# A change to a kernel

A Trainium2 kernel in raw Bass. Each change is traced through the code before it is run; then its result is given, and at the end why.

## The inputs

From the reference program:

~~~python
kernel_name = 'mk_prb_d1_jaxref_r8_6bbae1'
~~~

The reference program's inputs, by name, type and shape:

~~~text
L0_attn_x: float32 [32, 256, 128]
L0_attn_Wq: float32 [128, 128]
L0_attn_Wk: float32 [128, 128]
L0_attn_Wv: float32 [128, 128]
L0_attn_Wo: float32 [128, 128]
L0_ffn_ln1_w: float32 [128]
L0_ffn_ln1_b: float32 [128]
L0_ffn_in_proj_w: float32 [384, 128]
L0_ffn_in_proj_b: float32 [384]
L0_ffn_out_proj_w: float32 [128, 128]
L0_ffn_out_proj_b: float32 [128]
L0_ffn_ln2_w: float32 [128]
L0_ffn_ln2_b: float32 [128]
L0_ffn_router_w: float32 [8, 128]
L0_ffn_w1: float32 [8, 128, 256]
L0_ffn_w2: float32 [8, 256, 128]
~~~

## The kernel

This version passes the check below. Parts that the changes do not touch are left out, as marked.

~~~python
from contextlib import ExitStack
import concourse.bass as bass
from concourse import mybir
F32 = mybir.dt.float32
BF16 = mybir.dt.bfloat16
F16 = mybir.dt.float16
U32 = mybir.dt.uint32
I32 = mybir.dt.int32
ALU = mybir.AluOpType
ACT = mybir.ActivationFunctionType
AX = mybir.AxisListType
P = 128
NB, NS, E = 32, 256, 128
# ... lines 14 to 34 left out
ACT_AT = dict(shift1=0, copy_out=2, v=3, normalise=5, shift0=6, merged=7, x=7, features=9, output=14)
PE_PV = (6, 11, 15, 2)
TILES = 4
QUAD = 4
SEQ = 32
GPOS = TILES * QUAD
GROUPS = NS // GPOS
# ... lines 42 to 66 left out
def rest_steps(eng, step, first=0):
    for b in range(first, 3):
# ... lines 69 to 76 left out
def leading(b, p, h):
    prev, cur, nxt, prep, norm = present(b)
    if h + LEAD < H:
        return nxt, b + 1, 1 - p, h + LEAD
    return prep, b + 2, p, h + LEAD - H
def group_present(g):
    if not isinstance(g, int):
        return (True,) * 5
    return tuple(0 <= g + d < GROUPS for d in range(-1, 4))
def run_groups(eng, step):
# ... lines 87 to 91 left out
    for g in range(11, GROUPS + 1):
# ... lines 93 to 101 left out
def attention_and_experts_kernel(nc, x, Wq, Wk, Wv, Wo, ln1_w, ln1_b, in_w_t, in_b, out_w_t, out_b,
                                 ln2_w, ln2_b, router_t, w1, w2, out):
    ctx = ExitStack()
    with ctx:
        def sb(name, shape, dt=F32):
            return ctx.enter_context(nc.sbuf_tensor(name, shape, dt))
        def sem(name):
            return ctx.enter_context(nc.semaphore(name))
# ... lines 110 to 114 left out
        bank = [ctx.enter_context(nc.psum_tensor(f"bank{i}", [P, 512], F32)) for i in range(8)]
        row_scores = bank[0:3]
        col_scores = bank[3:5]
        pv_bank = bank[5]
        misc = bank[6:8]
        quad_scores, seq_bank, head_bank, tail_bank = bank[0:4], bank[4:6], bank[6], bank[7]
        turn_bank, up_bank, down_bank = misc, bank[3:5], bank[0:2]
# ... lines 122 to 127 left out
        norm = sb("norm", [P, 2])
# ... lines 129 to 284 left out
        s_feat = sem("s_feat")
# ... lines 286 to 330 left out
        s_sdiff = [sem(f"s_sdiff{k}") for k in range(QUAD)]
# ... lines 332 to 335 left out
        s_a_ps = sem("s_a_ps")
        s_a = sem("s_a")
        s_pj_ps = sem("s_pj_ps")
        s_xattn = sem("s_xattn")
        s_var2 = sem("s_var2")
        s_rstd2 = sem("s_rstd2")
        s_h2s = sem("s_h2s")
        s_h2_ps = sem("s_h2_ps")
        s_h2 = sem("s_h2")
        s_lg_ps = sem("s_lg_ps")
        s_top = sem("s_top")
        s_le = sem("s_le")
        s_pick = sem("s_pick")
        s_rank = sem("s_rank")
        s_spot = sem("s_spot")
        s_dup = sem("s_dup")
        s_scat = [sem(f"s_scat{p}") for p in range(2)]
        s_placed = [sem(f"s_placed{p}") for p in range(2)]
        s_acc = sem("s_acc")
        s_accd = [sem(f"s_accd{p}") for p in range(2)]
        s_blank = sem("s_blank")
        s_padded = sem("s_padded")
        s_table = sem("s_table")
        s_bx = [sem(f"s_bx{k}") for k in range(XBUFS)]
        s_turn_ps = sem("s_turn_ps")
        s_turned = sem("s_turned")
        s_up = sem("s_up")
        s_mid = sem("s_mid")
        s_down = sem("s_down")
# ... lines 365 to 371 stand in the diff
            own = Own()
            pool.memset(minus_half[:], -0.5).then_inc(s_pool, 1)
            pool.wait_ge(s_pool, own.next())
            pool.memset(epsilon[:], EPS).then_inc(s_pool, 1)
            pool.wait_ge(s_pool, own.next())
            pool.memset(halves[:], 0.5).then_inc(s_pool, 1)
            pool.wait_ge(s_pool, own.next())
            pool.memset(ones[:], 1.0).then_inc(s_ident, 1)
            pool.memset(ident[:], 0.0).then_inc(s_pool, 1)
            pool.wait_ge(s_pool, own.next())
            pool.affine_select(out=ident[:], in_=ident[:], compare_op=ALU.not_equal, fill=1.0,
                               base=0, pattern=[[-1, P]], channel_multiplier=1).then_inc(s_pool, 1)
            pool.wait_ge(s_pool, own.next())
            pool.tensor_copy(identh[:], ident[:]).then_inc(s_ident, 1)
            def attention_scales():
                pool.wait_ge(s_norm, 1)
                pool.tensor_tensor(root[:], norm[:], halves[:], ALU.pow)
                pool.tensor_tensor(unroot[:], norm[:], minus_half[:, 0:2], ALU.pow).then_inc(s_root, 1)
                pool.wait_ge(s_gain, 1)
                pool.tensor_tensor(gain_root[:], gain[:], minus_half[:, 0:1], ALU.pow)
                pool.tensor_tensor(var_scale[:], exp_scale[:], halves[:, 0:1], ALU.pow).then_inc(s_gain_root, 1)
            def scale_x(n):
                pool.wait_ge(s_var, n + 1)
                if positive(n):
                    pool.wait_ge(s_xn, n)
                pool.tensor_tensor(rstd[:], var_x[:], minus_half[:, 0:ST], ALU.pow).then_inc(s_pool, 1)
                pool.wait_ge(s_pool, own.next())
                pool.tensor_tensor(centre[:], minus_mean[:], rstd[:], ALU.mult).then_inc(s_rstd, 1)
            def features_squares(n):
                pool.wait_ge(s_feat, n + 1)
                if positive(n - 1):
                    pool.wait_ge(s_half_ps[1], n - 1)
                if isinstance(n, int) and n == 0:
                    pool.wait_ge(s_zeroed, 1)
                eight = feat[:].rearrange(flat)[:, :, 0:D]
                pool.tensor_tensor(sq[:].rearrange(flat), eight, eight, ALU.mult).then_inc(s_pool, 1)
                pool.wait_ge(s_pool, own.next())
                pool.tensor_tensor(sq[:, :, :, 0:4], sq[:, :, :, 0:4], sq[:, :, :, 4:8],
                                   ALU.add).then_inc(s_pool, 1)
                pool.wait_ge(s_pool, own.next())
                pool.tensor_tensor(sq[:, :, :, 0:2], sq[:, :, :, 0:2], sq[:, :, :, 2:4],
                                   ALU.add).then_inc(s_pool, 1)
                pool.wait_ge(s_pool, own.next())
                pool.tensor_tensor(sq[:, :, :, 0], sq[:, :, :, 0], sq[:, :, :, 1], ALU.add).then_inc(s_pool, 1)
                pool.wait_ge(s_pool, own.next())
            def features_high(p):
                pool.tensor_scalar(feat[:, :, :, D], sq[:, :, :, 0], var_scale[:, 0:1], None,
                                   ALU.mult).then_inc(s_pool, 1)
                pool.wait_ge(s_pool, own.next())
                pool.tensor_copy(parts[p][:, :, 0:FEAT], feat[:].rearrange(flat)).then_inc(s_pool, 1)
                pool.wait_ge(s_pool, own.next())
            def features_low(p):
                for a in range(2):
                    pool.tensor_copy(slots[p][:, a, :, 1 + a, :], slots[p][:, a, :, 0, :])
                for a in range(2):
                    ins = pool.tensor_tensor(slots[p][:, a, :, 2 - a, :], feat[:, a], slots[p][:, a, :, 0, :],
                                             ALU.subtract)
                ins.then_inc(s_stack, 1)
# ... lines 430 to 452 left out
                    pool.tensor_tensor(spare[:], epsilon[0:1, 0:1], epsilon[0:1, 0:1], ALU.add).then_inc(s_pool, 1)
                    pool.wait_ge(s_pool, own.next())
                for t in range(TILES):
                    j = t * TOPK + k
                    pool.indirect_dma_start(token_rows, bass.IndirectOffsetOnAxis(spots[p][:, j:j + 1], 0),
                                            rows[p][:, k, t, :].bitcast(U32), None).then_inc(s_scat[p], 16)
            def add_x(n, r):
                p = r % 2
                pool.wait_ge(s_xattn, n + 1)
                pool.wait_ge(s_xg[r], landed(n, r))
                if positive(n * 32 - 32 * p):
                    pool.wait_ge(s_accd[p], n * 32 - 32 * p)
                pool.tensor_tensor(acc[p][:], x1[:], xg[r][:], ALU.add).then_inc(s_acc, 1)
            def group_step(g, r):
                p = r % 2
                late, tail, head, norm, ahead = group_present(g)
                own.count = 0
                pool.sem_clear(s_pool)
                if isinstance(g, int) and g == -3:
                    masks()
                if isinstance(g, int) and g == -1:
                    attention_scales()
                if isinstance(g, int) and g == GROUPS - 2:
                    scale_x(0)
                if tail:
                    scales2(g)
                if late:
                    scatter(g - 1, 1 - p, 1)
                if isinstance(g, int) and g == GROUPS - 2:
# ... lines 482 to 493 stand in the diff
            def gather_ready(n, p):
                if isinstance(n, int) and n == 0:
                    for k in range(YBUFS):
                        pool.wait_ge(s_yd[k], 16 * ((BLOCKS - k + YBUFS - 1) // YBUFS))
                pool.wait_ge(s_placein[p], n * 16 + (32 - 16 * p))
                if positive(n - 1):
                    pool.wait_ge(s_pr_ps, n - 1)
                pool.tensor_tensor(spare[:], epsilon[0:1, 0:1], epsilon[0:1, 0:1], ALU.add).then_inc(s_pool, 1)
                pool.wait_ge(s_pool, own.next())
            def gather(p, k, st):
                pool.indirect_dma_start(ysel[p][:, k, st, :].bitcast(U32), None, expert_out,
                                        bass.IndirectOffsetOnAxis(place[p][:, st, k:k + 1], 0)
                                        ).then_inc(s_sel[p], 16)
            def add_selected(n, p):
                pool.wait_ge(s_sel[p], n * 32 + (64 - 32 * p))
                pool.tensor_tensor(ysel[p][:, 0], ysel[p][:, 0], ysel[p][:, 1], ALU.add).then_inc(s_ysum, 1)
            def store_blocks():
                pool.wait_ge(s_table, 1)
                for i in range(BLOCKS):
                    if i < FULL:
                        at = pool.value_load(table[0:1, 0, i:i + 1], min_val=0, max_val=XROWS - BLK)
                    else:
                        at = pool.value_load(tail_at[0:1, i - FULL:i - FULL + 1], min_val=0, max_val=XROWS - BLK)
                    if i == FULL:
                        for k in range(YBUFS):
                            pool.wait_ge(s_yd[k], 16 * ((FULL - k + YBUFS - 1) // YBUFS))
                    pool.wait_ge(s_y, i + 1)
                    pool.dma_start(expert_out[bass.ds(at, BLK), :].rearrange("(s p) e -> p s e", p=P),
                                   y_sb[i % YBUFS][:].bitcast(U32)).then_inc(s_yd[i % YBUFS], 16)
            def step(b, p):
# ... lines 524 to 552 stand in the diff
                pool.memset(below[:], 1.0)
                pool.memset(head_mask[:], 1.0).then_inc(s_pool, 1)
                pool.wait_ge(s_pool, own.next())
                pool.affine_select(out=below[:], in_=below[:], compare_op=ALU.is_ge, fill=0.0,
                                   base=-1, pattern=[[1, P]], channel_multiplier=-1)
                pool.affine_select(out=head_mask[:], in_=head_mask[:], compare_op=ALU.is_ge, fill=0.0,
                                   base=0, pattern=[[-D, H]], channel_multiplier=1).then_inc(s_pool, 1)
                pool.wait_ge(s_pool, own.next())
                pool.affine_select(out=head_mask[:], in_=head_mask[:], compare_op=ALU.is_ge, fill=0.0,
                                   base=D - 1, pattern=[[D, H]], channel_multiplier=-1).then_inc(s_pool, 1)
                pool.wait_ge(s_pool, own.next())
                pool.memset(seq_eye[0:SEQ], 0.0).then_inc(s_pool, 1)
                pool.wait_ge(s_pool, own.next())
                pool.affine_select(out=seq_eye[0:SEQ], in_=seq_eye[0:SEQ], compare_op=ALU.not_equal, fill=1.0,
                                   base=0, pattern=[[0, QUAD], [-1, SEQ]], channel_multiplier=1).then_inc(s_pool, 1)
                pool.wait_ge(s_pool, own.next())
                pool.memset(causal[0:SEQ], 0.0).then_inc(s_pool, 1)
                pool.wait_ge(s_pool, own.next())
                pool.affine_select(out=causal[0:SEQ], in_=causal[0:SEQ], compare_op=ALU.is_ge, fill=MASKED,
                                   base=0, pattern=[[0, H], [-1, SEQ]], channel_multiplier=1).then_inc(s_pool, 1)
                pool.wait_ge(s_pool, own.next())
                for e in range(NE):
                    pool.memset(index8[:, :, e:e + 1], float(e))
                for e in range(NE):
                    ins = pool.memset(expert_at[:, e:e + 1], float(e * CAP))
                ins.then_inc(s_ident, 1)
            def clear_values():
                pool.memset(Vexp[:], 0.0).then_inc(s_pool, 1)
                pool.wait_ge(s_pool, own.next())
                for q in range(QUAD):
# ... lines 583 to 592 stand in the diff
        def _(pe):
            def mm(o, l, r, start=True, stop=True):
                return pe.matmul(o, l, r, start=start, stop=stop, skip_group_check=True)
            def half16(m):
                return misc[m][:].bitcast(F16)
            def xn_transposes(n, p):
                pe.wait_ge(s_xn, n + 1)
# ... lines 600 to 606 stand in the diff
            def project_qk(n, p):
                pe.wait_ge(s_xt, n + 1)
                if isinstance(n, int) and n == 0:
                    pe.wait_ge(s_wqk, 1)
                out = x_bank(n)[:].rearrange("p (a s e) -> p s a e", a=2, s=ST)
                for st in range(ST):
                    ins = mm(out[:, st], xnT[p][:, st * P:(st + 1) * P], wqk[:].rearrange("p a h d -> p a (h d)"))
                ins.then_inc(s_qk_ps, 1)
            def project_v(n, p):
                for st in range(ST):
                    ins = mm(misc[1][:, st * P:(st + 1) * P], xnT[p][:, st * P:(st + 1) * P], wv[:])
                ins.then_inc(s_v_ps, 1)
            def stack_transposes(n, p, k):
                m = half16(0).rearrange("p (a g s t) -> p a g s t", a=2, g=HALF, s=ST)
                if k == 0:
                    pe.wait_ge(s_stack, n + 1)
                    if isinstance(n, int) and n == 0:
                        pe.wait_ge(s_zeroed, 1)
                for a in range(2):
                    for g in range(HALF):
                        for st in range(ST):
                            h = TILE_ROWS * (HALF * k + g)
                            ins = pe.transpose(m[:, a, g, st], stack[p][:, a, st, h:h + TILE_ROWS, :].rearrange(
                                "p h k -> p (h k)"), identh[:])
                ins.then_inc(s_half_ps[k], 1)
            def head_rows(h):
                return slice(ROWS * (h % TILE_ROWS), ROWS * (h % TILE_ROWS + 1)), h // TILE_ROWS
            def row_ready(n, i):
                if i % 8 == 0:
                    pe.wait_ge(s_half[i // 8], n + 1)
# ... lines 637 to 671 left out
            def out_transposes(b):
                pe.wait_ge(s_ot, b + 1)
                for u in range(2):
                    for st in range(ST):
                        c = (st * 2 + u) * P
                        ins = pe.transpose(misc[0][:, c:c + P], oT[:, u, st * P:(st + 1) * P], ident[:])
                ins.then_inc(s_on_ps, 1)
            def merge_transposes(b):
                pe.wait_ge(s_on, b + 1)
                for st in range(ST):
                    ins = pe.transpose(misc[0][:, st * P:(st + 1) * P],
                                       o_nat[:, st].rearrange("p h d -> p (h d)"), ident[:])
                ins.then_inc(s_oa_ps, 1)
            def project_out(b, p):
# ... lines 686 to 690 left out
                for st in range(ST):
                    to = misc[0][:, st * P:(st + 1) * P]
# ... lines 693 to 724 left out
            def causal_scores(n):
                for k in range(2):
                    pe.wait_ge(s_kexp[k], n + 1)
                for r in range(QUAD):
                    if positive(n):
                        pe.wait_ge(s_sdiff[r], n)
# ... lines 731 to 768 left out
                    ins = pe.transpose(tail_bank[:, q * P:(q + 1) * P], so_nat[:, q].rearrange("p h d -> p (h d)"),
                                       ident[:])
                ins.then_inc(s_a_ps, 1)
            def causal_out(n):
                pe.wait_ge(s_a, n + 1)
                for t in range(TILES):
                    mm(tail_bank[:, t * P:(t + 1) * P], aT[:, t].rearrange("p n s -> p (n s)"), out_wT[:], stop=False)
                    ins = mm(tail_bank[:, t * P:(t + 1) * P], ident[:], ob_row[:], start=False)
                ins.then_inc(s_pj_ps, 1)
            def h2_transposes(n, p):
                pe.wait_ge(s_h2s, n + 1)
                for t in range(TILES):
                    ins = pe.transpose(tail_bank[:, t * P:(t + 1) * P], rows[p][:, 0, t, 0:E], ident[:])
                ins.then_inc(s_h2_ps, 1)
            def router_logits(n):
                pe.wait_ge(s_h2, n + 1)
                for t in range(TILES):
                    ins = mm(tail_bank[:, t * NE:(t + 1) * NE], hn2T[:, t * P:(t + 1) * P], router[:])
                ins.then_inc(s_lg_ps, 1)
            def ranks(n):
                pe.wait_ge(s_pick, n + 1)
                mm(tail_bank[:, 0:(COLS + 1) * NE], below[:], pick[:].rearrange("p j e -> p (j e)"), stop=False)
                for j in range(COLS):
                    ins = mm(tail_bank[:, (j + 1) * NE:(COLS + 1) * NE].rearrange("p (j e) -> p j e", e=NE), onesb[:],
                             pick[:, j:j + 1, :].broadcast_to([P, COLS - j, NE]), start=False, stop=(j == COLS - 1))
                ins.then_inc(s_rank, 1)
            def group_step(g, r):
                p = r % 2
                late, tail, head, norm, ahead = group_present(g)
                if head:
# ... lines 799 to 804 stand in the diff
                    causal_pv(g)
                if late:
                    ranks(g - 1)
                if head:
                    causal_scores(g + 1)
                if tail:
                    merged_transposes(g)
                if head:
                    causal_v(g + 1)
                if tail:
                    causal_out(g)
                    if isinstance(g, int) and g == 0:
                        expert_biases()
                    keep_warm(g, 4)
# ... lines 819 to 825 stand in the diff
                    keep_warm(g, 4)
                if norm:
# ... lines 828 to 840 stand in the diff
                            row_pass(0, 0, i, st)
            def keep_warm(g, times):
                if isinstance(g, int) and g == 0:
                    return
                for i in range(times):
                    mm(seq_bank[0][:], onesb[:], causal[:].rearrange("k h t -> k (h t)"))
            def weight_sums():
                pe.wait_ge(s_masks, 1)
                mm(tail_bank[:, 2 * E:3 * E], bv_wide[:], out_wT[:])
                pe.wait_ge(s_centred, 1)
                mm(tail_bank[:, 0:2 * E], ones[:], wqk_sq[:]).then_inc(s_norm_ps, 1)
            def expert_biases():
                pe.wait_ge(s_bvw, 1)
                mm(seq_bank[0][:, SPARE_AT:SPARE_AT + 1], ones[:], w1_max[:])
                for e in range(NE):
                    for c in range(FC):
                        j = SPARE_AT + 1 + e * FC + c
                        ins = mm(seq_bank[0][:, j:j + 1], w1_sb[:, e, c * P:(c + 1) * P], ln2b[:, 0:1])
                ins.then_inc(s_bv_ps, 1)
            def turn(i):
                pe.wait_ge(s_bx[i % XBUFS], 32 * (i // XBUFS + 1))
                if i >= 2:
                    pe.wait_ge(s_turned, i - 1)
                for st in range(SUBS):
                    ins = pe.transpose(turn_bank[i % 2][:, st * P:(st + 1) * P], xrow[i % XBUFS][:, st, 0:E], ident[:])
                ins.then_inc(s_turn_ps, 1)
            def expert_up(i):
                pe.wait_ge(s_turned, i + 1)
                w, x = wrow[i % XBUFS], turned[i % 2]
# ... lines 870 to 886 left out
            def blocks():
                pe.wait_ge(s_spot, GROUPS)
                pe.wait_ge(s_zeroed, 2)
                pe.wait_ge(s_half[0], 2)
                pe.wait_ge(s_feat, 3)
# ... lines 892 to 902 left out
            def step(b, p):
                prev, cur, nxt, prep, norm = present(b)
                for h in range(H):
                    if cur:
# ... lines 907 to 910 left out
                    for half in range(ST):
                        if cur:
# ... lines 913 to 915 left out
                    if h == PE_AT["half1"] and nxt:
# ... lines 917 to 920 left out
                        stack_transposes(b + 1, 1 - p, 1)
# ... lines 922 to 929 left out
                    if h == PE_AT["half0"] and prep:
# ... lines 931 to 934 left out
                        stack_transposes(b + 2, p, 0)
                    if h == PE_AT["project"] and prev:
                        if prep:
                            pe.wait_ge(s_half[0], b + 3)
                        project_out(b - 1, 1 - p)
                    if h == PE_AT["v"] and nxt:
                        if cur:
                            pe.wait_ge(s_sht[1], b + 1)
                        else:
                            pe.wait_ge(s_feat, b + 3)
# ... lines 945 to 948 left out
                    if h == PE_AT["x"] and norm:
                        if nxt:
                            pe.wait_ge(s_sht[0], b + 2)
                        elif prep:
                            pe.wait_ge(s_feat, b + 3)
                        xn_transposes(b + 3, 1 - p)
                    if h == PE_AT["qk"] and norm:
                        project_qk(b + 3, 1 - p)
                    if h == PE_AT["shift1"] and nxt:
                        if norm:
                            pe.wait_ge(s_feat, b + 4)
# ... lines 960 to 964 left out
                    for g in range(3):
                        if h == PE_PV[g] and cur:
# ... lines 967 to 972 left out
        def _(dve):
# ... lines 974 to 987 left out
            def attention_norms():
                dve.wait_ge(s_norm_ps, 1)
                dve.tensor_tensor(ob_row[:], tail_bank[:, 2 * E:3 * E], ob_raw[:], ALU.add)
                dve.tensor_reduce(norm[:], tail_bank[:, 0:2 * E].rearrange("p (a e) -> p a e", a=2), AX.X,
                                  ALU.max).then_inc(s_setup, 1)
                dve.wait_ge(s_setup, 1)
                dve.tensor_scalar(norm[:], norm[:], float(E), 1.0e-30, ALU.mult, ALU.add).then_inc(s_norm, 1)
# ... lines 995 to 1011 left out
            def x_statistics(n, p):
                dve.wait_ge(s_x[p], n * 8 + (16 - 8 * p))
                if positive(n):
                    dve.wait_ge(s_xn, n)
                for st in range(ST):
                    ins = dve.bn_stats(stats[:, st, :], x_in[p][:, st, :])
                ins.then_inc(s_dve, 1)
                dve.wait_ge(s_dve, own.next())
                for st in range(ST):
                    ins = dve.bn_aggr(mv[:, st, :], stats[:, st, :])
                ins.then_inc(s_dve, 1)
                dve.wait_ge(s_dve, own.next())
                dve.tensor_scalar(var_x[:], mv[:, :, 1], EPS, None, ALU.add)
                dve.tensor_scalar(minus_mean[:], mv[:, :, 0], -1.0, None, ALU.mult).then_inc(s_var, 1)
            def half_out(n, p, k):
                dve.wait_ge(s_half_ps[k], n + 1)
                if positive(H * (n - 2) + 8 * k + 8):
                    dve.wait_ge(s_col, H * (n - 2) + 8 * k + 8)
                dve.tensor_copy(QKT[p][:, :, HALF * k:HALF * (k + 1), :],
                                misc[0][:].bitcast(F16).rearrange("p (a g s) -> p a g s", a=2, g=HALF)
                                ).then_inc(s_half[k], 1)
# ... lines 1033 to 1050 left out
            def normalise_out(b):
                dve.wait_ge(s_on_ps, b + 1)
                src = misc[0][:].rearrange("p (g c) -> p g c", c=SLOT)
# ... lines 1054 to 1075 left out
            def score_maxima(n, r):
# ... lines 1077 to 1082 left out
                dve.tensor_tensor(sdiff[:, r], ps, smax[:, r, :].unsqueeze(2).broadcast_to([P, H, SEQ]),
                                  ALU.subtract).then_inc(s_sdiff[r], 1)
# ... lines 1085 to 1144 left out
                    ins = dve.tensor_tensor(pick[:, k * TILES:(k + 1) * TILES, :], index8[:],
                                            topf[:, :, k:k + 1].broadcast_to([P, TILES, NE]), ALU.is_equal)
                ins.then_inc(s_pick, 1)
            def make_spots(n, p):
                dve.wait_ge(s_le, n + 1)
                dve.tensor_reduce(lsum[:], lexp[:], AX.X, ALU.add)
                dve.wait_ge(s_rank, n + 1)
                dve.tensor_tensor(spot[:], tail_bank[:, 0:COLS * NE].rearrange("p (j e) -> p j e", e=NE),
                                  base[:].unsqueeze(1).broadcast_to([P, COLS, NE]), ALU.add).then_inc(s_dve, 1)
                dve.wait_ge(s_dve, own.next())
                dve.reciprocal(lsum[:], lsum[:])
                dve.tensor_tensor(base[:], base[:], tail_bank[:, COLS * NE:(COLS + 1) * NE], ALU.add)
                dve.tensor_tensor(spot[:], spot[:], pick[:, 0:COLS, :], ALU.mult).then_inc(s_dve, 1)
                dve.wait_ge(s_dve, own.next())
                dve.tensor_tensor(rows[p][:, :, :, E].rearrange("p k t -> p t k"),
                                  lexp[:, :, 0:TOPK], lsum[:].unsqueeze(2).broadcast_to([P, TILES, TOPK]), ALU.mult)
                dve.tensor_reduce(spotf[:], spot[:], AX.X, ALU.add).then_inc(s_dve, 1)
                dve.wait_ge(s_dve, own.next())
                if positive(n * 32 - 32 * p):
                    dve.wait_ge(s_placed[p], n * 8 - 8 * p)
                dve.tensor_copy(spots[p][:].rearrange("p (t k) -> p k t", k=TOPK),
                                spotf[:].rearrange("p (k t) -> p k t", k=TOPK)).then_inc(s_spot, 1)
            def group_step(g, r):
                p = r % 2
                late, tail, head, norm, ahead = group_present(g)
                own.count = 0
                dve.sem_clear(s_dve)
                if tail:
                    score_maxima(g, 1)
                    block_transposes(g, 0)
# ... lines 1175 to 1186 stand in the diff
                    attention_norms()
                if tail:
                    score_maxima(g, 3)
                    if isinstance(g, int) and g == 0:
                        weight_maximum()
                        attention_scales()
                    if isinstance(g, int) and g == 1:
                        bias_columns()
                    for r in range(1, QUAD):
# ... lines 1196 to 1201 stand in the diff
                if tail:
                    causal_normalise(g, 0)
                if late:
                    make_spots(g - 1, 1 - p)
                if tail:
# ... lines 1207 to 1212 stand in the diff
                if isinstance(g, int) and g == -1:
                    attention_gains()
                if isinstance(g, int) and g == 1:
                    expert_weights()
            def group_setup():
                dve.wait_ge(s_group, 16 * 8)
                dve.wait_ge(s_ident, 3)
                for r in range(1, QUAD):
                    dve.tensor_copy(causal[r * SEQ:(r + 1) * SEQ], causal[0:SEQ])
                    dve.tensor_copy(seq_eye[r * SEQ:(r + 1) * SEQ], seq_eye[0:SEQ])
                dve.memset(pick[:, COLS, :], 0.0)
                dve.tensor_copy(base[:], expert_at[:])
                dve.tensor_scalar(ln2w_top[:], ln2w[:], 1.0 / H2_TOP, None, ALU.mult)
                dve.tensor_copy(bv_wide[:], in_bT[:, 2:3].broadcast_to([P, P]))
                dve.tensor_scalar(ln2w_abs[:], ln2w[:], -1.0, None, ALU.mult)
                dve.tensor_reduce(quad_mask[:], head_mask[:].rearrange("p (r j) -> p j r", r=QUAD), AX.X,
                                  ALU.add).then_inc(s_dve, 1)
                dve.wait_ge(s_dve, own.next())
                dve.tensor_scalar(head_bias[:], quad_mask[:], in_bT[:, 1:2], None, ALU.mult)
                dve.tensor_tensor(ln2w_abs[:], ln2w_abs[:], ln2w[:], ALU.max).then_inc(s_masks, 1)
            def weight_maximum():
                dve.wait_ge(s_masks, 1)
                dve.wait_ge(s_dma_w1, 16)
                dve.tensor_reduce(w1_max[:], w1_sb[:].rearrange("p e f -> p (e f)"), AX.X, ALU.max)
                dve.tensor_reduce(w1_scale[:], w1_sb[:].rearrange("p e f -> p (e f)"), AX.X, ALU.min).then_inc(s_dve, 1)
                dve.wait_ge(s_dve, own.next())
                dve.tensor_scalar(w1_scale[:], w1_scale[:], -1.0, None, ALU.mult).then_inc(s_dve, 1)
                dve.wait_ge(s_dve, own.next())
                dve.tensor_tensor(w1_max[:], w1_max[:], w1_scale[:], ALU.max).then_inc(s_dve, 1)
                dve.wait_ge(s_dve, own.next())
# ... lines 1243 to 1333 left out
            def step(b, p):
                prev, cur, nxt, prep, norm = present(b)
                own.count = 0
                dve.sem_clear(s_dve)
                for h in range(H):
                    if h == DVE_AT["half1"] and nxt:
                        half_out(b + 1, 1 - p, 1)
                    if h == DVE_AT["out"] and prev:
                        normalise_out(b - 1)
                    if h == DVE_AT["half0"] and prep:
                        half_out(b + 2, p, 0)
                    if h == DVE_AT["statistics"] and norm:
                        x_statistics(b + 3, 1 - p)
# ... lines 1347 to 1381 left out
        def _(act):
# ... lines 1383 to 1388 left out
            def normalise_x(n, p):
                act.wait_ge(s_rstd, n + 1)
                if positive(n):
                    act.wait_ge(s_xt_ps, n)
                for st in range(ST):
                    ins = act.activation(xn[:, st, :], x_in[p][:, st, :], ACT.Identity, bias=centre[:, st:st + 1],
                                         scale=rstd[:, st:st + 1])
                ins.then_inc(s_xn, 1)
            def x_out(n, p):
                act.wait_ge(s_xt_ps, n + 1)
                if positive(n - 1):
                    act.wait_ge(s_v_ps, n - 1)
                act.copy(xnT[p][:], x_bank(n)[:, 0:NS]).then_inc(s_xt, 1)
            def features(n):
                act.wait_ge(s_qk_ps, n + 1)
                if positive(n):
                    act.wait_ge(s_stack, n)
                act.copy(feat[:].rearrange(flat)[:, :, 0:D],
                         x_bank(n)[:].rearrange("p (g d) -> p g d", d=D)).then_inc(s_feat, 1)
            def merged_out(b):
# ... lines 1409 to 1411 left out
                act.copy(oT_all[:], misc[0][:, 0:NS]).then_inc(s_oa, 1)
            def take_output(b, p):
# ... lines 1414 to 1416 left out
                act.copy(z_out[p][:].rearrange("p s e -> p (s e)"), misc[0][:, 0:NS]).then_inc(s_z, 1)
            def v_out(n, p):
# ... lines 1419 to 1423 left out
                act.copy(V[p][:, :, SLOT:].rearrange("p s (h k) -> p s h k", k=BLOCK)[:, :, :, 0:D],
                         misc[1][:, 0:NS].rearrange("p (s h d) -> p s h d", s=ST, h=H)).then_inc(s_v, 1)
# ... lines 1426 to 1432 left out
            def shift_out(n, k):
# ... lines 1434 to 1436 left out
                act.copy(shiftT[k][:], misc[1][:].bitcast(F16)[0:SROWS, 0:NS]).then_inc(s_sht[k], 1)
# ... lines 1438 to 1471 left out
            def causal_exp(n, r):
                act.wait_ge(s_sdiff[r], n + 1)
# ... lines 1474 to 1495 left out
            def merged_rows(n):
                act.wait_ge(s_a_ps, n + 1)
                if positive(n):
                    act.wait_ge(s_pj_ps, n)
                act.copy(aT[:], tail_bank[:].rearrange("p (n t s) -> p t n s", n=QUAD, t=TILES)).then_inc(s_a, 1)
            def normalise_x1(n, p):
                act.wait_ge(s_rstd2, n + 1)
                if positive(n * 64 - 64 * p):
                    act.wait_ge(s_scat[p], n * 64 - 64 * p)
                for t in range(TILES):
                    ins = act.activation(rows[p][:, 0, t, 0:E], x1[:, t, :], ACT.Identity, bias=rbias2[:, t:t + 1],
                                         scale=rstd2[:, t:t + 1])
                ins.then_inc(s_h2s, 1)
            def second_rows(n, p):
                act.wait_ge(s_h2s, n + 1)
                act.copy(rows[p][:, 1, :, 0:E], rows[p][:, 0, :, 0:E]).then_inc(s_dup, 1)
            def h2_out(n):
                act.wait_ge(s_h2_ps, n + 1)
                if positive(n):
                    act.wait_ge(s_lg_ps, n)
                act.activation(hn2T[:], tail_bank[:], ACT.Identity, bias=ln2b[:, 0:1],
                               scale=ln2w_top[:, 0:1]).then_inc(s_h2, 1)
            def router_exp(n):
                act.wait_ge(s_top, n + 1)
                if positive(n):
                    act.wait_ge(s_spot, n)
                act.activation(lexp[:], ldiff[:], ACT.Exp).then_inc(s_le, 1)
            def group_step(g, r):
                p = r % 2
# ... lines 1525 to 1532 stand in the diff
                    merged_rows(g)
                if head:
                    causal_exp(g + 1, 0)
                    expand_v(g + 1)
                if norm:
                    residual_rows(g + 2, (r + 2) % 4)
                    hn_out(g + 2)
                if head:
# ... lines 1541 to 1552 stand in the diff
                    causal_exp(g + 1, 2)
                if tail:
                    h2_out(g)
                if head:
# ... lines 1557 to 1564 stand in the diff
                if tail:
                    router_exp(g)
            def hidden(i):
                w = wrow[i % XBUFS][:, BIAS_AT:WROW].bitcast(F32)
                if i >= 2:
                    act.wait_ge(s_down, i - 1)
                for c in range(FC):
                    act.wait_ge(s_up, FC * i + c + 1)
                    act.activation(hmid[i % 2][c][:], up_bank[c][:], ACT.Gelu, bias=w[:, c:c + 1],
                                   scale=up_scale[:, 0:1]).then_inc(s_mid, 1)
            def blocks():
                for i in range(BLOCKS):
                    hidden(i)
            def step(b, p):
                prev, cur, nxt, prep, norm = present(b)
                for h in range(H):
                    if cur:
                        probabilities(b, h)
                    if h == ACT_AT["normalise"] and norm:
                        normalise_x(b + 3, 1 - p)
                    if h == ACT_AT["copy_out"] and prev:
                        copy_out(b - 1)
                    if h == ACT_AT["features"] and norm:
                        features(b + 3)
                    if h == ACT_AT["shift1"] and cur and not (isinstance(b, int) and b == 0):
                        shift_out(b, 1)
                    if h == ACT_AT["v"] and nxt:
                        v_out(b + 1, 1 - p)
                    if h == ACT_AT["merged"] and prev:
                        merged_out(b - 1)
# ... lines 1595 to 1598 left out
                    if h == ACT_AT["x"] and norm:
                        x_out(b + 3, 1 - p)
# ... lines 1601 to 1608 left out
        def _(sp):
# ... lines 1610 to 1647 left out
            def group_step(g, r):
                p = r % 2
                late, tail, head, norm, ahead = group_present(g)
# ... lines 1651 to 1665 left out
                if tail:
# ... lines 1667 to 1718 left out
            def blocks():
# ... lines 1720 to 1722 left out
                for p in range(2):
                    sp.wait_ge(s_scat[p], 16 * COLS * GROUPS // 2)
                for i in range(BLOCKS):
                    load_block(i)
            def step(b, p):
                prev, cur, nxt, prep, norm = present(b)
                if cur:
# ... lines 1730 to 1732 left out
                if cur:
                    load_base(b, p)
                if norm and not (isinstance(b, int) and b + 4 >= NB):
# ... lines 1736 to 1743 left out
            for p in range(2):
                sp.wait_ge(s_accd[p], 64 * GROUPS // 2)
                sp.wait_ge(s_placed[p], 16 * GROUPS // 2)
# ... lines 1747 to 1769 left out
~~~

## The check

Each version is built for the chip and then run in the instruction-level simulator with its race detector on. The run must end, and the outputs must be finite and agree with the reference within bounds. A version can fail by a data race, a semaphore race, a deadlock, NaN or inf, wrong values, a read of memory that it has not written, or a refusal by the build. The simulator fills memory that was never written with NaN and refuses most reads of bytes that still belong to an earlier tile.

## Change 1, to the kernel above

~~~diff
--- before.py
+++ after.py
@@ -365,7 +365,7 @@
         s_y = sem("s_y")
         s_yd = [sem(f"s_yd{k}") for k in range(YBUFS)]
         def x_bank(n):
-            return {0: misc[0], 1: bank[3]}[n] if isinstance(n, int) and n < 2 else misc[1]
+            return misc[0] if isinstance(n, int) and n < 2 else misc[1]
         block = ctx.enter_context(nc.Block())
         @block.gpsimd
         def _(pool):
@@ -482,12 +482,15 @@
                     features_squares(0)
                     features_high(0)
                     features_low(0)
-                if isinstance(g, int) and g == GROUPS - 1:
                     scale_x(1)
                 if ahead:
                     scales(g + 3)
                 if tail:
                     add_x(g, r)
+                    if isinstance(g, int) and g == GROUPS - 1:
+                        features_squares(1)
+                        features_high(1)
+                        features_low(1)
                     scatter(g, p, 0)
                 if isinstance(g, int) and g == -3:
                     clear_values()
@@ -524,29 +527,37 @@
                 prev, cur, nxt, prep, norm = present(b)
                 own.count = 0
                 pool.sem_clear(s_pool)
-                first = isinstance(b, int) and b == 0
+                early = isinstance(b, int) and b <= 0
+                second = isinstance(b, int) and b == 1
                 if norm:
                     scale_x(b + 3)
+                if second:
+                    gather(1 - p, 1, 0)
+                    gather(1 - p, 1, 1)
+                if cur and not early:
+                    gather_ready(b, p)
+                    gather(p, 0, 0)
+                if second:
+                    gather(p, 0, 1)
                 if prev:
                     add_selected(b - 1, 1 - p)
-                if cur and not first:
-                    gather_ready(b, p)
-                    gather(p, 0, 0)
-                if prep and not first:
+                if prep and not early and not second:
                     features_low(p)
-                if cur and not first:
+                if cur and not early and not second:
                     gather(p, 0, 1)
                 if norm:
                     features_squares(b + 3)
-                if first:
+                if cur and not early:
+                    gather(p, 1, 0)
+                if norm:
+                    features_high(1 - p)
+                if early:
+                    features_low(1 - p)
+                if cur and early:
                     gather_ready(b, p)
                     gather(p, 0, 0)
                     gather(p, 0, 1)
-                if cur:
-                    gather(p, 1, 0)
-                if norm:
-                    features_high(1 - p)
-                if cur:
+                if cur and not early:
                     gather(p, 1, 1)
             def masks():
                 pool.memset(onesb[:], 1.0)
@@ -583,10 +594,7 @@
                     pool.memset(Vexp[q * SEQ:(q + 1) * SEQ, :, :, q, D:D + 1], 1.0).then_inc(s_vones, 1)
                     pool.wait_ge(s_vones, q + 1)
             run_groups(pool, group_step)
-            features_squares(1)
-            features_high(1)
             step(-1, 1)
-            features_low(0)
             store_blocks()
             rest_steps(pool, step)
         @block.tensor
@@ -600,7 +608,7 @@
                 if isinstance(n, int) and n == 0:
                     pe.wait_ge(s_vexp, GROUPS)
                 if isinstance(n, int) and n == 1:
-                    pe.wait_ge(s_sdiff[3], GROUPS)
+                    pe.wait_ge(s_feat, 1)
                 for st in range(ST):
                     ins = pe.transpose(x_bank(n)[:, st * P:(st + 1) * P], xn[:, st, :], ident[:])
                 ins.then_inc(s_xt_ps, 1)
@@ -799,6 +807,9 @@
                     causal_k(g + 1)
                 if isinstance(g, int) and g == -1:
                     weight_sums()
+                if isinstance(g, int) and g == GROUPS:
+                    pe.wait_ge(s_feat, 2)
+                    stack_transposes(0, 0, 0)
                 if late:
                     router_logits(g - 1)
                 if tail:
@@ -819,7 +830,7 @@
                 if isinstance(g, int) and g == GROUPS - 2:
                     xn_transposes(0, 0)
                 if isinstance(g, int) and g == GROUPS - 1:
-                    stack_transposes(0, 0, 0)
+                    xn_transposes(1, 1)
                 if norm:
                     hn_transposes(g + 2)
                 if tail:
@@ -828,13 +839,13 @@
                     causal_q(g + 2)
                 if tail:
                     keep_warm(g, 4)
+                if isinstance(g, int) and g == GROUPS - 1:
+                    project_qk(1, 1)
+                if tail:
                     h2_transposes(g, p)
                 if isinstance(g, int) and g == GROUPS - 2:
                     project_qk(0, 0)
-                if isinstance(g, int) and g == GROUPS - 1:
-                    xn_transposes(1, 1)
                 if isinstance(g, int) and g == GROUPS:
-                    project_qk(1, 1)
                     for i in range(LEAD):
                         row_ready(0, i)
                         for st in range(ST):
@@ -1175,12 +1186,10 @@
                 if late:
                     make_x1(g - 1, 1 - p)
                     x1_statistics(g - 1)
-                if isinstance(g, int) and g == GROUPS:
-                    half_out(0, 0, 0)
                 if tail:
                     score_maxima(g, 2)
-                if isinstance(g, int) and GROUPS - 2 <= g < GROUPS:
-                    x_statistics(g + 2 - GROUPS, g % 2)
+                if isinstance(g, int) and g == GROUPS - 2:
+                    x_statistics(0, 0)
                 if norm:
                     group_statistics(g + 2, (r + 2) % 4)
                 if isinstance(g, int) and g == -1:
@@ -1196,6 +1205,7 @@
                         block_transposes(g, r)
                 if isinstance(g, int) and g == GROUPS:
                     block_numbers()
+                    half_out(0, 0, 0)
                 if late:
                     choose_values(g - 1)
                     choose_experts(g - 1)
@@ -1207,6 +1217,8 @@
                     causal_normalise(g, 1)
                 if head:
                     score_maxima(g + 1, 0)
+                if isinstance(g, int) and g == GROUPS - 2:
+                    x_statistics(1, 1)
                 if isinstance(g, int) and g == -2:
                     group_setup()
                     attention_setup()
@@ -1525,8 +1537,8 @@
                 late, tail, head, norm, ahead = group_present(g)
                 if late:
                     second_rows(g - 1, 1 - p)
-                if isinstance(g, int) and g == GROUPS:
-                    features(1)
+                if isinstance(g, int) and g == GROUPS - 1:
+                    normalise_x(1, 1)
                 if norm:
                     centred_rows(g + 2, (r + 2) % 4)
                 if tail:
@@ -1541,12 +1553,14 @@
                     causal_exp(g + 1, 1)
                 if isinstance(g, int) and g == GROUPS - 2:
                     normalise_x(0, 0)
+                if isinstance(g, int) and g == GROUPS - 1:
+                    x_out(1, 1)
                 if tail:
                     normalise_x1(g, p)
                 if isinstance(g, int) and g == GROUPS - 2:
                     x_out(0, 0)
                 if isinstance(g, int) and g == GROUPS - 1:
-                    normalise_x(1, 1)
+                    features(1)
                 if norm:
                     take_q(g + 2)
                 if head:
@@ -1557,8 +1571,6 @@
                     causal_exp(g + 1, 3)
                 if isinstance(g, int) and g == GROUPS - 2:
                     features(0)
-                if isinstance(g, int) and g == GROUPS - 1:
-                    x_out(1, 1)
                 if norm:
                     expand_k(g + 2, 0)
                     expand_k(g + 2, 1)
~~~

### Trace

1. The diff, hunk by hunk.
- `x_bank`: n=1 moves from `bank[3]` to `misc[0]` (`bank[6]`, also `head_bank`).
- Pool groups: `scale_x(1)` moves from g=15 to g=14. `features_squares/high/low(1)` enter g=15, after `add_x`. They touch `rstd`, `centre`, `sq`, `feat`, `parts[1]` and `slots[1]`.
- Pool `step`: gathers and feature parts are reordered for b=0, b=1 and the rest (`ysel`, `s_sel`).
- Pool, after the groups: the features calls outside the groups are removed.
- PE `xn_transposes`: n=1 waits on `s_feat` ≥ 1, not `s_sdiff[3]`.
- PE groups: `stack_transposes(0,0,0)` moves to g=16 behind `s_feat` ≥ 2. `xn_transposes(1,1)` moves earlier within g=15, and `project_qk(1,1)` moves earlier, from g=16 to g=15.
- DVE groups: `half_out(0,0,0)` moves after `block_numbers`. `x_statistics(1,1)` moves from the middle of g=15 to the end of g=14 (`s_x[1]`, `s_xn`, `stats`, `mv`, `s_var`).
- ACT groups: `normalise_x(1,1)`, `x_out(1,1)` and `features(1)` are all in g=15 (`s_rstd`, `s_xn`, `s_xt_ps`, `s_xt`, `s_feat`).

2. Numbers. `GROUPS = NS // GPOS` = 256 / 16 = 16. `group_present(14)` gives late, tail and head true (groups 13, 14, 15) and norm and ahead false. At g=15 only late and tail hold. At g=16 only late holds.

3. `x_bank(1)` in `misc[0]`. Can the new transposes overwrite x(0)'s projection before it has been read? `features(0)` reads `x_bank(0)` and increments `s_feat` to 1. `xn_transposes(1)` now opens with `pe.wait_ge(s_feat, 1)`. The Trainium skill ties an engine-attached increment to completion, so the read has finished. At g=15 `head` and `norm` are false, so the printed guards keep head-bank work out. Closed.

4. `stack_transposes(0,0,0)` writes `half16(0)`, also `misc[0]`. At g=16 it waits on `s_feat` ≥ 2, which `features(1)` reaches only after reading `misc[0]`. `half_out(0,0,0)` then waits on `s_half_ps[0]` ≥ 1. Closed for the bank.

5. The DVE move. At the end of g=14 the order is `causal_normalise(14, 1)`, `score_maxima(15, 0)`, `x_statistics(1, 1)`. With n=1, p=1 the latter issues `dve.wait_ge(s_x[p], n * 8 + (16 - 8 * p))`, a wait for 16 on `s_x[1]`. Then comes `if positive(n): dve.wait_ge(s_xn, n)`, a wait for `s_xn` ≥ 1. The body of `positive` is left out. Its uses guard first-trip waits such as `positive(n)` before a wait for n, so n=1 takes the wait. Who raises `s_xn` to 1, and can that engine get there while DVE stands here?

6. `s_xn` is incremented in `normalise_x`, by `ins.then_inc(s_xn, 1)`. The first call is ACT's `normalise_x(0, 0)` in g=14. The ACT body there reads, in order: `second_rows(13, ..)`, `merged_rows(14)`, `causal_exp(15, 0)` and `expand_v(15)`, then under `if head:` `causal_exp(g + 1, 1)`, and only then `normalise_x(0, 0)`. So `causal_exp(15, 1)` stands in front of it on ACT's in-order stream.

7. `causal_exp(n, r)` begins with `act.wait_ge(s_sdiff[r], n + 1)`, so `causal_exp(15, 1)` needs `s_sdiff[1]` ≥ 16. The producer is `score_maxima(n, r)`, whose subtract carries `.then_inc(s_sdiff[r], 1)`.

8. Counting `s_sdiff[1]`. The DVE `group_step` calls `score_maxima(g, 1)` once under `if tail:`, as its first work after `dve.sem_clear(s_dve)`. Tail groups start at g=0. After g=0 the value is 1, after g=11 it is 12, and after g=14 it is 15. The call that brings 16 is `score_maxima(15, 1)` at the top of g=15. The other calls in the body are `score_maxima(g, 2)`, `score_maxima(g, 3)` and `score_maxima(g + 1, 0)`, which increment other semaphores of the list.

9. Cycle. DVE at the end of g=14 waits on `s_xn` ≥ 1. ACT at g=14 has not reached `normalise_x(0, 0)`, because it waits on `s_sdiff[1]` ≥ 16 with the value at 15. The sixteenth increment is DVE work placed after the DVE wait. Could either step around the other? The Trainium skill calls the ScalarE and VectorE queues strict FIFO, so neither can. The cycle holds on every schedule.

10. Does the old placement support this reading? There `x_statistics(1,1)` followed `score_maxima(15, 1)` and `score_maxima(15, 2)`, so `s_sdiff[1]` already had 16 coming and ACT could pass `causal_exp(15, 1)` to `normalise_x(0, 0)`. The wait was satisfiable there. The move took it in front of its own prerequisite. Only `score_maxima(15, 0)` remains before it, which serves r=0 and not r=1.

11. Could `normalise_x(0, 0)` be held for another reason, or released by another path? It also needs `s_rstd` ≥ 1, from Pool's `scale_x(0)`, which needs `s_var` ≥ 1 from `x_statistics(0, 0)` in the middle of g=14. Those can finish, but they do not remove ACT's earlier wait on `s_sdiff[1]`.

12. Pool's `scale_x(1)` at g=14 waits on `s_var` ≥ 2 and `s_xn` ≥ 1, both behind the same cycle. It follows `features_squares(0)`, which waits on `s_feat` ≥ 1. `features(0)` on ACT comes after `causal_exp(15, 3)`, so Pool stalls at that earlier wait. It is a victim, not a second cause.

13. The remaining places come later in the run. In Pool `step`, b=1 issues `gather(1 - p, 1, 0)` and `(.., 1, 1)` for block 0 before `add_selected(0, ..)`, whose `s_sel` target for n=0, p=0 is 64. For b=0 the `early` branch issues only `gather(p, 0, 0)` and `(p, 0, 1)`, 32 increments, and b=1 supplies the other 32, so the count fits. At b=-1, `features_low(1 - p)` with p=1 gives `features_low(0)`, as the removed line did. The run stops before any of these.

14. Weighing. The changed bank reuse closes on `s_feat`. The DVE/ACT cycle through `s_xn` and `s_sdiff[1]` does not close, needs no timing assumption, and is met at group 14. No race was found among the changed accesses that come before it. The forecast is a hang, with DVE held in `x_statistics(1, 1)` and ACT in `causal_exp(15, 1)`.

Verdict before the run: it deadlocks (chance of passing: 3 in 100).

### Result

The version deadlocked.

~~~text
DeadlockException: Deadlock detected!
simulate(): machine quiescent with 11 timeline(s) still parked — deadlock:
  Core 0: DVE waits for ACT, ACT waits for DVE.
  The program has branches, so an instruction said to be still to come may never run.
  Core 0: DVE is stuck at I-8731 (BNStats, kernel.py:1028): s_xn (Sem122) is 0 and must be >= 1. ACT I-10767 (Activation, kernel.py:1406) would add 1, but comes 3 instructions after I-10763, where ACT is stuck; 9 more instructions would add to it.
  Core 0: ACT is stuck at I-10763 (EventSemaphore, just before kernel.py:1488): s_sdiff1 (Sem188) is 15 and must be >= 16. DVE I-8744 (TensorTensor, kernel.py:1094) would add 1, but comes 9 instructions after I-8731, where DVE is stuck.
  Core 0: SP is stuck at I-12089 (DMACopy, kernel.py:1655): s_acc (Sem222) is 14 and must be >= 15. PL I-659 (TensorTensor, kernel.py:465) would add 1, but comes 26 instructions after I-617, where PL is stuck; 1 more instruction would add to it.
  Core 0: PL is stuck at I-617 (EventSemaphore, just before kernel.py:444): s_var2 (Sem2
~~~

## Trying a fix

Step 9 found this cycle: DVE I-8731 needs `s_xn` >= 1, ACT I-10763 needs `s_sdiff1` at 16 with 15 present. A repair must put `x_statistics(1, 1)` behind `score_maxima(15, 1)`. Its former place, after `score_maxima(15, 2)`, still feeds Pool's earlier `scale_x(1)`.

~~~diff
--- before.py
+++ after.py
@@ -1189,6 +1189,6 @@
                 if tail:
                     score_maxima(g, 2)
-                if isinstance(g, int) and g == GROUPS - 2:
-                    x_statistics(0, 0)
+                if isinstance(g, int) and GROUPS - 2 <= g < GROUPS:
+                    x_statistics(g + 2 - GROUPS, g % 2)
                 if norm:
                     group_statistics(g + 2, (r + 2) % 4)
@@ -1218,6 +1218,4 @@
                 if head:
                     score_maxima(g + 1, 0)
-                if isinstance(g, int) and g == GROUPS - 2:
-                    x_statistics(1, 1)
                 if isinstance(g, int) and g == -2:
                     group_setup()
~~~

ACT can pass `causal_exp(15, 1)` before DVE waits for `normalise_x(0, 0)`. Pool's `scale_x(1)` then gets `s_var` 2 from work that precedes `score_maxima(15, 3)`, which `features(0)` needs anyway. All other moves stay. The remaining risk is a second fault in the reordered gathers, or a left-out wait around the shared `misc[0]`; the printed counts for both fit, so a pass is likely. Chance of passing: 85 in 100.

The patched version passed the check.

The run confirms that the patch cures the cycle in the simulator; the patched version was not run on a chip. The word "must" in the reasoning before that run is too strict: by the printed order, putting ACT's `normalise_x(0, 0)` before `causal_exp(15, 1)` would break this cycle too, untried. The patch adds no wait. It gives up one move, the second statistics call at the end of DVE's group 14. A place directly after `block_transposes(g, 0)` in group 15 would, by the printed order, also serve, untried. The other hunks passed together, so none is proven alone.

## Why change 1 failed

The rule comes from the code and the message: an engine's in-order stream must not wait for something that depends on its own later work. In the older kernel, both `score_maxima(15, 1)` and `score_maxima(15, 2)` stood before the second statistics call.

A chip would hang too (not run): the Trainium skill calls the ScalarE and VectorE queues strict FIFO and names unsatisfiable semaphore waits as a cause of hangs.

The trace in hindsight. The verdict was right, and steps 5 to 9 decided it.

Step 12 is false in "Pool stalls at that earlier wait", meaning `features_squares(0)`. The message has PL at a wait on `s_var2`, likely in `scales2(14)`, which the code issues before `features_squares(0)`. Pool is still only a victim.

Step 5 inferred the left-out body of `positive`; the message settles that the wait on `s_xn` is taken for n=1. Step 3's clearance of the bank leaned partly on left-out lines. The patched version keeps the bank reuse and gather order examined in steps 3, 4 and 13, and it passed the check.

To carry over. When work with a semaphore wait is moved earlier on an in-order engine, follow the wait to its producer and list what that producer's engine must pass first; none of it may need work that now follows the moved wait.
